# A change to a kernel

A Trainium2 kernel in Tile for eight cores. Each change is traced through the code before it is run; then its result is given, and at the end why.

## The inputs

From the reference program:

~~~python
kernel_name = 'mk_xattn_ffn_d1_seqx_r2_36c7b2'
~~~

The reference program's inputs, by name, type and shape, before any split over the cores:

~~~text
x: bfloat16 [32, 100, 512]
ctx_1024: bfloat16 [32, 722, 512]
L0_xattn_WQ: bfloat16 [512, 512]
L0_xattn_WK: bfloat16 [512, 512]
L0_xattn_WV: bfloat16 [512, 512]
L0_xattn_Wfc: bfloat16 [512, 512]
L0_xattn_bfc: bfloat16 [512]
L0_ffn_gate_w: bfloat16 [16, 512]
L0_ffn_Wg: bfloat16 [16, 1024, 512]
L0_ffn_Wu: bfloat16 [16, 1024, 512]
L0_ffn_Wd: bfloat16 [16, 512, 1024]
L0_ffn_Ws_g: bfloat16 [1024, 512]
L0_ffn_Ws_u: bfloat16 [1024, 512]
L0_ffn_Ws_d: bfloat16 [512, 1024]
~~~

## The kernel

This version passes the check below.

~~~python
import concourse.bass as bass
import concourse.tile as tile
from concourse import mybir
from concourse.masks import make_identity
BF = mybir.dt.bfloat16
F32 = mybir.dt.float32
ALU = mybir.AluOpType
ACT = mybir.ActivationFunctionType
AX = mybir.AxisListType.X
P = 128
NB = 4
T = 100
D = 512
DC = D // P
H = 16
DK = 32
E = 16
EL = 2
F = 1024
FC = F // P
CAP = 12
NT = NB * T
R = 8
SL = NB * CAP
NEG = -1e30
GROUP = [list(range(8))]
SEGS = [(0, 0, 0, 12, 0), (1, 0, 12, 4, 0), (1, 1, 0, 8, 4), (2, 1, 8, 8, 0), (2, 2, 0, 4, 8), (3, 2, 4, 12, 0)]
BLOCKS = {0: [0], 1: [0, 1], 2: [1, 2], 3: [2]}
def input_shard_spec():
    ax = ("core_a", "core_b", "hbm")
    return {
        "x": (ax, None, None),
        "ctx_1024": (ax, None, None),
        "L0_ffn_Wg": (ax, None, None),
        "L0_ffn_Wu": (ax, None, None),
        "L0_ffn_Wd": (ax, None, None),
    }
def kernel(tc, ins, outs):
    nc = tc.nc
    out = outs[0]
    x, ctx = ins["x"], ins["ctx_1024"]
    from contextlib import ExitStack
    es = ExitStack()
    with es:
        cp = es.enter_context(tc.tile_pool(name="const", bufs=1))
        wp = es.enter_context(tc.tile_pool(name="wts", bufs=1))
        ap = es.enter_context(tc.tile_pool(name="acts", bufs=1))
        sp = es.enter_context(tc.tile_pool(name="small", bufs=4))
        tp = es.enter_context(tc.tile_pool(name="tmp", bufs=3))
        att = ExitStack()
        aw = att.enter_context(tc.tile_pool(name="att", bufs=1))
        at = att.enter_context(tc.tile_pool(name="attmp", bufs=2))
        pp = es.enter_context(tc.tile_pool(name="ps", bufs=3, space=bass.MemoryType.PSUM))
        def ps(tag, shape, dt=F32):
            return pp.tile(shape, dt, name="ps_" + tag, tag=tag, bufs={"s": 2, "t": 2, "m": 2, "d": 2}[tag])
        xt = aw.tile([T, NB, D], BF, name="xt")
        ct = aw.tile([T, NB, D], BF, name="ct")
        bfc = cp.tile([T, D], BF, name="bfc")
        gw = cp.tile([E, D], BF, name="gw")
        nc.sync.dma_start(out=ct[:], in_=ctx[:, 0:T, :].rearrange("b t d -> t b d"))
        for b in range(0, NB, 2):
            nc.scalar.dma_start(out=xt[:, b:b + 2, :], in_=x[b:b + 2, :, :].rearrange("b t d -> t b d"))
        nc.scalar.dma_start(out=bfc[:], in_=ins["L0_xattn_bfc"][:].unsqueeze(0).to_broadcast([T, D]))
        nc.scalar.dma_start(out=gw[:], in_=ins["L0_ffn_gate_w"][:, :])
        def wload(name, src, rows, cols, wp=wp):
            t = wp.tile([P, cols // P, rows], BF, name=name)
            nc.sync.dma_start_transpose(out=t[:], in_=src)
            return t
        wk = wload("wk", ins["L0_xattn_WK"][:, :], D, D, aw)
        wv = wload("wv", ins["L0_xattn_WV"][:, :], D, D, aw)
        wq = wload("wq", ins["L0_xattn_WQ"][:, :], D, D, aw)
        wfc = wload("wfc", ins["L0_xattn_Wfc"][:, :], D, D, aw)
        wsg = wload("wsg", ins["L0_ffn_Ws_g"][:, :], F, D)
        wsu = wload("wsu", ins["L0_ffn_Ws_u"][:, :], F, D)
        wsd = wload("wsd", ins["L0_ffn_Ws_d"][:, :], D, F)
        wg, wu, wd = [], [], []
        for e in range(EL):
            wg.append(wload("wg%d" % e, ins["L0_ffn_Wg"][e, :, :], F, D))
            wu.append(wload("wu%d" % e, ins["L0_ffn_Wu"][e, :, :], F, D))
        for e in range(EL):
            wd.append(wload("wd%d" % e, ins["L0_ffn_Wd"][e, :, :], D, F))
        ident = cp.tile([P, P], BF, name="ident")
        make_identity(nc, ident[:])
        mask = cp.tile([T, 4, T], BF, name="mask")
        nc.gpsimd.memset(mask[:], 0.0)
        nc.gpsimd.affine_select(out=mask[:], in_=mask[:], compare_op=ALU.is_ge, fill=NEG, base=0,
                                pattern=[[0, 4], [-1, T]], channel_multiplier=1)
        nhalf = cp.tile([T, NB], F32, name="nhalf")
        nc.vector.memset(nhalf[:], -0.5)
        onesP = cp.tile([P, T], F32, name="onesP")
        nc.vector.memset(onesP[:], 1.0)
        def stats(src, mv):
            st = sp.tile([T, 6], F32, name="st")
            nc.vector.bn_stats(st[:], src)
            nc.vector.bn_aggr(mv, st[:])
        def rstd_of(var, n):
            r = sp.tile([T, n], F32, name="rstd%d" % n)
            nc.vector.tensor_scalar(r[:], var, 1e-5, None, op0=ALU.add)
            nc.gpsimd.tensor_tensor(r[:], r[:], nhalf[:, :n], op=ALU.pow)
            return r
        kz = aw.tile([P, DC, 4, NT], BF, name="kz")
        for o in range(DC):
            (nc.vector if o < 2 else nc.gpsimd).memset(kz[:, o, :, :].bitcast(F32), 0.0)
        va = aw.tile([T, NB, H, DK + 1], BF, name="va")
        nc.gpsimd.memset(va[:, :, :, DK:DK + 1], 1.0)
        qT = aw.tile([P, DC, NT], BF, name="qT")
        xT = aw.tile([P, DC, NT], BF, name="xT")
        cT = aw.tile([P, DC, NT], BF, name="cT")
        for b in range(NB):
            pc = ps("t", [P, DC, T], BF)
            for c in range(DC):
                nc.tensor.transpose(pc[:, c, :], ct[:, b, c * P:(c + 1) * P], ident[:T, :T])
            nc.scalar.copy(cT[:, :, b * T:(b + 1) * T], pc[:])
        mv1 = cp.tile([T, NB, 2], F32, name="mv1")
        for b in range(NB):
            stats(xt[:, b, :], mv1[:, b, :])
        rs1 = rstd_of(mv1[:, :, 1], NB)
        for o in range(DC):
            pk = ps("m", [P, NT])
            for c in range(DC):
                nc.tensor.matmul(pk[:], wk[:, c, o * P:(o + 1) * P], cT[:, c, :], start=c == 0, stop=c == DC - 1)
            for i in range(4):
                s = slice(32 * i, 32 * i + 32)
                if i % 2:
                    nc.scalar.copy(kz[s, o, i, :], pk[s, :])
                else:
                    nc.vector.tensor_copy(kz[s, o, i, :], pk[s, :])
        def st_v(b):
            pv = ps("d", [T, D])
            for c in range(DC):
                nc.tensor.matmul(pv[:], cT[:, c, b * T:(b + 1) * T], wv[:, c, :], start=c == 0, stop=c == DC - 1)
            nc.scalar.copy(va[:, b, :, 0:DK], pv[:].rearrange("p (h k) -> p h k", k=DK))
        st_v(0)
        st_v(1)
        for b in range(NB):
            xn = at.tile([T, D], BF, name="xn")
            nc.vector.tensor_scalar(xn[:], xt[:, b, :], mv1[:, b, 0:1], rs1[:, b:b + 1],
                                    op0=ALU.subtract, op1=ALU.mult)
            px = ps("t", [P, DC, T], BF)
            for c in range(DC):
                nc.tensor.transpose(px[:, c, :], xn[:, c * P:(c + 1) * P], ident[:T, :T])
            nc.vector.tensor_copy(xT[:, :, b * T:(b + 1) * T], px[:])
        for o in range(DC):
            pq = ps("m", [P, NT])
            for c in range(DC):
                nc.tensor.matmul(pq[:], wq[:, c, o * P:(o + 1) * P], xT[:, c, :], start=c == 0, stop=c == DC - 1)
            nc.scalar.mul(qT[:, o, :], pq[:], DK ** -0.5)
        identf = cp.tile([P, P], F32, name="identf")
        make_identity(nc, identf[:])
        xb = aw.tile([T, NB, D], F32, name="xb")
        for b in range(NB):
            nc.gpsimd.tensor_tensor(xb[:, b, :], xt[:, b, :], bfc[:], op=ALU.add)
        gwT = cp.tile([P, DC, E], F32, name="gwT")
        gsum = cp.tile([T, E], F32, name="gsum")
        x1 = ap.tile([T, NB, D], F32, name="x1")
        hh = ap.tile([T, NB, D], BF, name="hh")
        hT = ap.tile([P, DC, NT], BF, name="hT")
        lg = ap.tile([T, NB, E], F32, name="lg")
        pex, pTs, yns, yTs, zs, rsb = {}, {}, {}, {}, {}, {}
        def st_a(b, o):
            bs = slice(b * T, (b + 1) * T)
            if o == 0:
                pex[b] = at.tile([T, H, T], BF, name="pex")
            s_ps = ps("s", [T, 4, T])
            nc.tensor.matmul(s_ps[:], ident[:T, :T], mask[:], start=True, stop=False)
            nc.tensor.matmul(s_ps[:], qT[:, o, bs], kz[:, o, :, bs], start=False, stop=True)
            nm = sp.tile([T, 4], F32, name="nm")
            nc.vector.tensor_reduce(nm[:], s_ps[:], axis=AX, op=ALU.max, negate=True)
            for i in range(4):
                nc.scalar.activation(pex[b][:, 4 * o + i, :], s_ps[:, i, :], ACT.Exp, bias=nm[:, i:i + 1])
        def st_b(b, g):
            if g == 0:
                pTs[b] = at.tile([T, H, T], BF, name="pT")
            pt = ps("t", [T, 8, T], BF)
            for h in range(8):
                nc.tensor.transpose(pt[:, h, :], pex[b][:, 8 * g + h, :], ident[:T, :T])
            nc.vector.tensor_copy(pTs[b][:, 8 * g:8 * g + 8, :], pt[:])
        def st_c(b, g):
            if g == 0:
                yns[b] = at.tile([T, H, DK], BF, name="yn")
            py = ps("m", [T, 8, DK + 1])
            for h in range(8):
                nc.tensor.matmul(py[:, h, :], pTs[b][:, 8 * g + h, :], va[:, b, 8 * g + h, :], start=True, stop=True)
            ri = sp.tile([T, 8], F32, name="ri")
            nc.vector.reciprocal(ri[:], py[:, :, DK])
            nc.vector.tensor_tensor(yns[b][:, 8 * g:8 * g + 8, :], py[:, :, 0:DK],
                                    ri[:].unsqueeze(2).to_broadcast([T, 8, DK]), op=ALU.mult)
        def st_d0(b):
            pyT = ps("d", [P, DC, T], BF)
            ynf = yns[b][:].rearrange("p h k -> p (h k)")
            for c in range(DC):
                nc.tensor.transpose(pyT[:, c, :], ynf[:, c * P:(c + 1) * P], ident[:T, :T])
            yTs[b] = at.tile([P, DC, T], BF, name="yT")
            nc.scalar.copy(yTs[b][:], pyT[:])
        def st_d1(b):
            bs = slice(b * T, (b + 1) * T)
            pf = ps("d", [T, D])
            for c in range(DC):
                nc.tensor.matmul(pf[:], yTs[b][:, c, :], wfc[:, c, :], start=c == 0, stop=c == DC - 1)
            nc.vector.tensor_tensor(x1[:, b, :], pf[:], xb[:, b, :], op=ALU.add)
            mv = sp.tile([T, 2], F32, name="mv")
            stats(x1[:, b, :], mv[:])
            r = rstd_of(mv[:, 1:2], 1)
            pxT = ps("d", [P, DC, T])
            for c in range(DC):
                nc.tensor.transpose(pxT[:, c, :], x1[:, b, c * P:(c + 1) * P], identf[:T, :T])
            x1T = at.tile([P, DC, T], F32, name="x1T")
            nc.scalar.copy(x1T[:], pxT[:])
            nb = sp.tile([T, 1], F32, name="nb")
            nc.vector.scalar_tensor_tensor(nb[:], mv[:, 0:1], -1.0, r[:], op0=ALU.mult, op1=ALU.mult)
            nc.scalar.activation(hh[:, b, :], x1[:, b, :], ACT.Identity, bias=nb[:], scale=r[:])
            zs[b], rsb[b] = x1T, (r, nb)
        def st_e(b):
            bs = slice(b * T, (b + 1) * T)
            pgl = ps("d", [T, E])
            for c in range(DC):
                nc.tensor.matmul(pgl[:], zs[b][:, c, :], gwT[:, c, :], start=c == 0, stop=c == DC - 1)
            r, nb = rsb[b]
            gm = sp.tile([T, E], F32, name="gm")
            nc.vector.tensor_scalar(gm[:], gsum[:], nb[:], None, op0=ALU.mult)
            nc.vector.scalar_tensor_tensor(lg[:, b, :], pgl[:], r[:], gm[:], op0=ALU.mult, op1=ALU.add)
            ph = ps("d", [P, DC, T], BF)
            for c in range(DC):
                nc.tensor.transpose(ph[:, c, :], hh[:, b, c * P:(c + 1) * P], ident[:T, :T])
            nc.scalar.copy(hT[:, :, bs], ph[:])
        def st_g():
            pg = ps("t", [P, DC, E], BF)
            for c in range(DC):
                nc.tensor.transpose(pg[:, c, :], gw[:, c * P:(c + 1) * P], ident[:E, :E])
            nc.vector.tensor_copy(gwT[:], pg[:])
            pg = ps("m", [T, E])
            for c in range(DC):
                nc.tensor.matmul(pg[:], onesP[:], gwT[:, c, :], start=c == 0, stop=c == DC - 1)
            nc.vector.tensor_copy(gsum[:], pg[:])
        st_a(0, 0)
        st_a(0, 1)
        steps = {}
        for b in range(NB):
            h = 2 * b
            for off, fn in ((0, lambda b=b: (st_a(b, 0), st_a(b, 1))), (1, lambda b=b: (st_a(b, 2), st_a(b, 3))),
                            (1, lambda b=b: st_b(b, 0)), (2, lambda b=b: (st_c(b, 0), st_b(b, 1))),
                            (3, lambda b=b: (st_c(b, 1), st_d0(b))), (4, lambda b=b: st_d1(b)),
                            (5, lambda b=b: st_e(b))):
                steps.setdefault(h + off, []).append((off, fn))
        steps[0] = []
        steps[1].append((0, lambda: st_v(2)))
        steps[1].append((0, lambda: st_v(3)))
        steps[2].append((2, st_g))
        for h in sorted(steps):
            for off, fn in sorted(steps[h], key=lambda p: -p[0]):
                fn()
        ones = cp.tile([NB * E, T], F32, name="ones")
        nc.gpsimd.memset(ones[:], 1.0)
        jv = cp.tile([T, CAP], F32, name="jv")
        nc.gpsimd.iota(jv[:], pattern=[[1, CAP]], base=1, channel_multiplier=0, allow_small_or_imprecise_dtypes=True)
        wmat = ap.tile([T, NB, 2, EL, R, 16], BF, name="wmat")
        nc.gpsimd.memset(wmat[:].rearrange("p b k e r i -> p (b k e r i)").bitcast(F32), 0.0)
        m = sp.tile([T, NB], F32, name="m")
        nc.vector.tensor_reduce(m[:], lg[:], axis=AX, op=ALU.max)
        nc.vector.tensor_tensor(lg[:], lg[:], m[:].unsqueeze(2).to_broadcast([T, NB, E]), op=ALU.subtract)
        ex = ap.tile([T, NB, E], F32, name="ex")
        nc.scalar.activation(ex[:], lg[:], ACT.Exp)
        sm = sp.tile([T, NB], F32, name="sm")
        nc.vector.tensor_reduce(sm[:], ex[:], axis=AX, op=ALU.add)
        rs = sp.tile([T, NB], F32, name="rs")
        nc.vector.reciprocal(rs[:], sm[:])
        sc = ap.tile([T, NB, E], F32, name="sc")
        nc.vector.tensor_tensor(sc[:], ex[:], rs[:].unsqueeze(2).to_broadcast([T, NB, E]), op=ALU.mult)
        NE = NB * E
        pst = ps("m", [NE, T])
        nc.tensor.transpose(pst[:], sc[:].rearrange("p b e -> p (b e)"), identf[:T, :T])
        scT = ap.tile([NE, T], F32, name="scT")
        nc.vector.tensor_copy(scT[:], pst[:])
        m8a = sp.tile([NE, 8], F32, name="m8a")
        nc.vector.max(m8a[:], scT[:])
        sc2 = ap.tile([NE, T], F32, name="sc2")
        nc.vector.match_replace(sc2[:], m8a[:], scT[:], -1.0)
        m8b = sp.tile([NE, 8], F32, name="m8b")
        nc.vector.max(m8b[:], sc2[:])
        maskT = ap.tile([NE, T], F32, name="maskT")
        nc.vector.tensor_scalar(maskT[:], scT[:], m8b[:, 3:4], None, op0=ALU.is_ge)
        posT = ap.tile([NE, T], F32, name="posT")
        nc.vector.tensor_tensor_scan(posT[:], ones[:], maskT[:], 0.0, op0=ALU.mult, op1=ALU.add)
        mposT = ap.tile([NE, T], BF, name="mposT")
        nc.vector.tensor_tensor(mposT[:], posT[:], maskT[:], op=ALU.mult)
        pmp = ps("m", [T, NE], BF)
        nc.tensor.transpose(pmp[:], mposT[:], ident[:NE, :NE])
        mpos = ap.tile([T, NB, E], F32, name="mpos")
        nc.vector.tensor_copy(mpos[:].rearrange("p b e -> p (b e)"), pmp[:])
        oh = ap.tile([T, NB, E, CAP], BF, name="oh")
        for b in range(NB):
            nc.vector.tensor_tensor(oh[:, b, :, :], mpos[:, b, :].unsqueeze(2).to_broadcast([T, E, CAP]),
                                    jv[:].unsqueeze(1).to_broadcast([T, E, CAP]), op=ALU.is_equal)
        snd = ap.tile([P, R, EL, DC, NB, CAP], BF, name="snd")
        rcv = ap.tile([P, R, EL, DC, SL], BF, name="rcv")
        for b in range(NB):
            for c2 in range(2):
                pd = ps("t", [P, 2, E * CAP])
                for c in range(2):
                    cc_ = 2 * c2 + c
                    nc.tensor.matmul(pd[:, c, :], hh[:, b, cc_ * P:(cc_ + 1) * P],
                                     oh[:, b, :, :].rearrange("p e j -> p (e j)"), start=True, stop=True)
                dst = snd[:, :, :, 2 * c2:2 * c2 + 2, b, :].rearrange("p s e c j -> p c (s e) j")
                src = pd[:].rearrange("p c (s j) -> p c s j", j=CAP)
                if c2:
                    nc.scalar.copy(dst, src)
                else:
                    nc.vector.tensor_copy(dst, src)
        att.close()
        fp = es.enter_context(tc.tile_pool(name="ffn", bufs=1))
        eos = [fp.tile([P, EL, D], BF, name="eos%d" % k) for k in range(3)]
        eor = [fp.tile([P, EL, D], BF, name="eor%d" % k) for k in range(3)]
        fin = [fp.tile([T, D], BF, name="fin%d" % b) for b in range(NB)]
        gat = [fp.tile([T, R, D], BF, name="gat%d" % b) for b in range(NB)]
        shared = [rcv[:].rearrange("p r e c s -> p r (e c s)")] + [t[:] for t in eor] + [t[:] for t in gat]
        with tc.collective(replica_groups=GROUP, shared_outs=shared, sems=8) as cc:
            sem = list(cc.sems)
            inc = cc.remote_dma_broadcast_einops(
                rcv[:].rearrange("p r e c s -> p r (e c s)"), snd[:].rearrange("p r e c b j -> p r (e c b j)"),
                remote_sem=sem[0], rearrange="R p S f -> S p R f")
            cc.wait_inc(sem[0], 16, acquire=[rcv[:]])
            wT = ap.tile([P, EL, 6, T], BF, name="wT")
            blk = {}
            n = 0
            for b in range(NB):
                for kk, k in enumerate(BLOCKS[b]):
                    blk[(b, k)] = n
                    n += 1
            for (b, k, i0, ni, j0) in SEGS:
                kk = BLOCKS[b].index(k)
                for e in range(EL):
                    nc.gpsimd.tensor_tensor(
                        wmat[:, b, kk, e, :, i0:i0 + ni],
                        oh[:, b, :, j0:j0 + ni].rearrange("p (r e) j -> p e r j", e=EL)[:, e, :, :],
                        sc[:, b, :].rearrange("p (r e) -> p e r", e=EL)[:, e, :].unsqueeze(2).to_broadcast([T, R, ni]),
                        op=ALU.mult)
            def ffn_up(wgt, wut, rhs_of, n, hdst, split):
                for f in range(FC):
                    fs = slice(f * P, (f + 1) * P)
                    g_ps, u_ps = ps("s", [P, n]), ps("m", [P, n])
                    for c in range(DC):
                        nc.tensor.matmul(g_ps[:], wgt[:, c, fs], rhs_of(c), start=c == 0, stop=c == DC - 1)
                    for c in range(DC):
                        nc.tensor.matmul(u_ps[:], wut[:, c, fs], rhs_of(c), start=c == 0, stop=c == DC - 1)
                    ga = tp.tile([P, NT], BF, name="ga")
                    nc.scalar.activation(ga[:, :n], g_ps[:], ACT.Gelu)
                    if split:
                        nc.vector.tensor_tensor(
                            hdst[:, f, :, :, :].rearrange("p k r i -> p r k i"),
                            ga[:, :n].rearrange("p (r k i) -> p r k i", r=R, k=3),
                            u_ps[:].rearrange("p (r k i) -> p r k i", r=R, k=3), op=ALU.mult)
                    else:
                        nc.vector.tensor_tensor(hdst[:, f, :], ga[:, :n], u_ps[:], op=ALU.mult)
            hs = fp.tile([P, FC, NT], BF, name="hs")
            ffn_up(wsg, wsu, lambda c: hT[:, c, :], NT, hs, False)
            for e in range(EL):
                pw = ps("t", [P, 6, T], BF)
                for (b, k), n in blk.items():
                    kk = BLOCKS[b].index(k)
                    nc.tensor.transpose(pw[:, n, :], wmat[:, b, kk, e, :, :].rearrange("p r i -> p (r i)"), ident[:T, :T])
                nc.vector.tensor_copy(wT[:, e, :, :], pw[:])
            def shared_down(b, po, stop):
                for f in range(FC):
                    nc.tensor.matmul(po[:], hs[:, f, b * T:(b + 1) * T], wsd[:, f, :], start=f == 0, stop=stop and f == FC - 1)
            for b in range(2):
                po = ps("t", [T, D])
                shared_down(b, po, True)
                nc.vector.tensor_tensor(x1[:, b, :], po[:], x1[:, b, :], op=ALU.add)
            he = [fp.tile([P, FC, 3, R, 16], BF, name="he%d" % e) for e in range(EL)]
            for e in range(EL):
                ffn_up(wg[e], wu[e], lambda c: rcv[:, :, e, c, :], R * SL, he[e], True)
            for k in range(3):
                for e in range(EL):
                    pe2 = ps("t", [P, D])
                    for f in range(FC):
                        nc.tensor.matmul(pe2[:], he[e][:, f, k, :, :].rearrange("p r i -> p (r i)"), wd[e][:, f, :],
                                         start=f == 0, stop=f == FC - 1)
                    if e:
                        nc.scalar.copy(eos[k][:, e, :], pe2[:])
                    else:
                        nc.vector.tensor_copy(eos[k][:, e, :], pe2[:])
                cc.remote_dma_broadcast_einops(
                    eor[k][:].rearrange("p e d -> p (e d)"), eos[k][:].rearrange("p e d -> p (e d)"),
                    remote_sem=sem[1 + k], rearrange="R (S p) f -> S (R p) f")
                cc.wait_inc(sem[1 + k], 16, acquire=[eor[k][:]])
            ov = out.rearrange("(r b) t d -> b t r d", b=NB)
            pos = {}
            for b in (2, 3):
                pos[b] = ps("s", [T, D])
                shared_down(b, pos[b], False)
            for b in range(NB):
                if b < 2:
                    pos[b] = ps("m", [T, D])
                last = (BLOCKS[b][-1], EL - 1)
                first = (BLOCKS[b][0], 0)
                for k in BLOCKS[b]:
                    for e in range(EL):
                        nc.tensor.matmul(pos[b][:], wT[:, e, blk[(b, k)], :], eor[k][:, e, :],
                                         start=b < 2 and (k, e) == first, stop=(k, e) == last)
                nc.vector.tensor_tensor(fin[b][:], pos[b][:], x1[:, b, :], op=ALU.add)
                cc.remote_dma_broadcast_einops(gat[b][:], fin[b][:], remote_sem=sem[4 + b], repeat="R p f -> S p R f")
                cc.wait_inc(sem[4 + b], 16, acquire=[gat[b][:]])
                nc.sync.dma_start(out=ov[b], in_=gat[b][:])
~~~

## The check

Each version is built for the chip and then run in the instruction-level simulator with its race detector on. The run must end, and the outputs must be finite and agree with the reference within bounds. A version can fail by a data race, a semaphore race, a deadlock, NaN or inf, wrong values, a read of memory that it has not written, or a refusal by the build. The simulator fills memory that was never written with NaN and refuses most reads of bytes that still belong to an earlier tile. Tile gives a tile its slot at its first write; tiles of one tag take their slots in the order in which the code first writes them, while other ready work may be reordered; a deadlock over slots is found when the kernel is built. The race detector takes semaphore waits and drains, with what follows from them, as order. Queue order serves between TensorE's matmuls and transposes, except in the row-tile case below; on another engine it does not order a compute instruction's write after an earlier compute instruction's read, whatever the distance. It also counts as data races, when nothing orders them, two engines on one PSUM bank and 32-partition quadrant, reads included; two matmuls from different row tiles of one tiling mode into one bank and quadrant; and two Pool instructions in which different Q7 cores both read or both write the same 16 partitions, the cores being counted from each operand's start partition. A wait on an engine's compute instruction covers its earlier compute instructions. Most reads of SBUF or PSUM bytes last written under another tensor's name are refused, padding included.

## Change 1, to the kernel above

~~~diff
--- before.py
+++ after.py
@@ -58,17 +58,17 @@
         bfc = cp.tile([T, D], BF, name="bfc")
         gw = cp.tile([E, D], BF, name="gw")
         nc.sync.dma_start(out=ct[:], in_=ctx[:, 0:T, :].rearrange("b t d -> t b d"))
-        for b in range(0, NB, 2):
-            nc.scalar.dma_start(out=xt[:, b:b + 2, :], in_=x[b:b + 2, :, :].rearrange("b t d -> t b d"))
-        nc.scalar.dma_start(out=bfc[:], in_=ins["L0_xattn_bfc"][:].unsqueeze(0).to_broadcast([T, D]))
-        nc.scalar.dma_start(out=gw[:], in_=ins["L0_ffn_gate_w"][:, :])
+        nc.scalar.dma_start(out=xt[:, 0:2, :], in_=x[0:2, :, :].rearrange("b t d -> t b d"))
         def wload(name, src, rows, cols, wp=wp):
             t = wp.tile([P, cols // P, rows], BF, name=name)
             nc.sync.dma_start_transpose(out=t[:], in_=src)
             return t
         wk = wload("wk", ins["L0_xattn_WK"][:, :], D, D, aw)
+        nc.sync.dma_start(out=xt[:, 2:4, :], in_=x[2:4, :, :].rearrange("b t d -> t b d"))
         wv = wload("wv", ins["L0_xattn_WV"][:, :], D, D, aw)
         wq = wload("wq", ins["L0_xattn_WQ"][:, :], D, D, aw)
+        nc.scalar.dma_start(out=bfc[:], in_=ins["L0_xattn_bfc"][:].unsqueeze(0).to_broadcast([T, D]))
+        nc.scalar.dma_start(out=gw[:], in_=ins["L0_ffn_gate_w"][:, :])
         wfc = wload("wfc", ins["L0_xattn_Wfc"][:, :], D, D, aw)
         wsg = wload("wsg", ins["L0_ffn_Ws_g"][:, :], F, D)
         wsu = wload("wsu", ins["L0_ffn_Ws_u"][:, :], F, D)
@@ -79,6 +79,8 @@
             wu.append(wload("wu%d" % e, ins["L0_ffn_Wu"][e, :, :], F, D))
         for e in range(EL):
             wd.append(wload("wd%d" % e, ins["L0_ffn_Wd"][e, :, :], D, F))
+        zero = cp.tile([P, D], BF, name="zero")
+        nc.vector.memset(zero[:].bitcast(F32), 0.0)
         ident = cp.tile([P, P], BF, name="ident")
         make_identity(nc, ident[:])
         mask = cp.tile([T, 4, T], BF, name="mask")
@@ -98,19 +100,28 @@
             nc.vector.tensor_scalar(r[:], var, 1e-5, None, op0=ALU.add)
             nc.gpsimd.tensor_tensor(r[:], r[:], nhalf[:, :n], op=ALU.pow)
             return r
+        man = ExitStack()
+        man.enter_context(tc.manual_schedule(engines={mybir.EngineType.PE}))
         kz = aw.tile([P, DC, 4, NT], BF, name="kz")
         for o in range(DC):
             (nc.vector if o < 2 else nc.gpsimd).memset(kz[:, o, :, :].bitcast(F32), 0.0)
         va = aw.tile([T, NB, H, DK + 1], BF, name="va")
         nc.gpsimd.memset(va[:, :, :, DK:DK + 1], 1.0)
+        kT = aw.tile([P, DC, NT], BF, name="kT")
         qT = aw.tile([P, DC, NT], BF, name="qT")
         xT = aw.tile([P, DC, NT], BF, name="xT")
         cT = aw.tile([P, DC, NT], BF, name="cT")
+        def warm(n):
+            pz = ps("s", [P, D])
+            for _ in range(n):
+                nc.tensor.matmul(pz[:], zero[:, 0:P], zero[:], start=True, stop=True)
+        warm(7)
         for b in range(NB):
             pc = ps("t", [P, DC, T], BF)
             for c in range(DC):
                 nc.tensor.transpose(pc[:, c, :], ct[:, b, c * P:(c + 1) * P], ident[:T, :T])
-            nc.scalar.copy(cT[:, :, b * T:(b + 1) * T], pc[:])
+            (nc.scalar.copy if b % 2 else nc.vector.tensor_copy)(cT[:, :, b * T:(b + 1) * T], pc[:])
+        warm(2)
         mv1 = cp.tile([T, NB, 2], F32, name="mv1")
         for b in range(NB):
             stats(xt[:, b, :], mv1[:, b, :])
@@ -119,12 +130,10 @@
             pk = ps("m", [P, NT])
             for c in range(DC):
                 nc.tensor.matmul(pk[:], wk[:, c, o * P:(o + 1) * P], cT[:, c, :], start=c == 0, stop=c == DC - 1)
+            nc.scalar.copy(kT[:, o, :], pk[:])
             for i in range(4):
                 s = slice(32 * i, 32 * i + 32)
-                if i % 2:
-                    nc.scalar.copy(kz[s, o, i, :], pk[s, :])
-                else:
-                    nc.vector.tensor_copy(kz[s, o, i, :], pk[s, :])
+                nc.vector.tensor_copy(kz[s, o, i, :], kT[s, o, :])
         def st_v(b):
             pv = ps("d", [T, D])
             for c in range(DC):
@@ -147,12 +156,11 @@
             nc.scalar.mul(qT[:, o, :], pq[:], DK ** -0.5)
         identf = cp.tile([P, P], F32, name="identf")
         make_identity(nc, identf[:])
-        xb = aw.tile([T, NB, D], F32, name="xb")
-        for b in range(NB):
-            nc.gpsimd.tensor_tensor(xb[:, b, :], xt[:, b, :], bfc[:], op=ALU.add)
+        x1 = ap.tile([T, NB, D], F32, name="x1")
+        for b in range(NB):
+            nc.gpsimd.tensor_tensor(x1[:, b, :], xt[:, b, :], bfc[:], op=ALU.add)
         gwT = cp.tile([P, DC, E], F32, name="gwT")
         gsum = cp.tile([T, E], F32, name="gsum")
-        x1 = ap.tile([T, NB, D], F32, name="x1")
         hh = ap.tile([T, NB, D], BF, name="hh")
         hT = ap.tile([P, DC, NT], BF, name="hT")
         lg = ap.tile([T, NB, E], F32, name="lg")
@@ -192,26 +200,25 @@
                 nc.tensor.transpose(pyT[:, c, :], ynf[:, c * P:(c + 1) * P], ident[:T, :T])
             yTs[b] = at.tile([P, DC, T], BF, name="yT")
             nc.scalar.copy(yTs[b][:], pyT[:])
-        def st_d1(b):
-            bs = slice(b * T, (b + 1) * T)
+        def st_fc(b):
             pf = ps("d", [T, D])
             for c in range(DC):
                 nc.tensor.matmul(pf[:], yTs[b][:, c, :], wfc[:, c, :], start=c == 0, stop=c == DC - 1)
-            nc.vector.tensor_tensor(x1[:, b, :], pf[:], xb[:, b, :], op=ALU.add)
+            nc.vector.tensor_tensor(x1[:, b, :], pf[:], x1[:, b, :], op=ALU.add)
             mv = sp.tile([T, 2], F32, name="mv")
             stats(x1[:, b, :], mv[:])
             r = rstd_of(mv[:, 1:2], 1)
-            pxT = ps("d", [P, DC, T])
-            for c in range(DC):
-                nc.tensor.transpose(pxT[:, c, :], x1[:, b, c * P:(c + 1) * P], identf[:T, :T])
-            x1T = at.tile([P, DC, T], F32, name="x1T")
-            nc.scalar.copy(x1T[:], pxT[:])
             nb = sp.tile([T, 1], F32, name="nb")
             nc.vector.scalar_tensor_tensor(nb[:], mv[:, 0:1], -1.0, r[:], op0=ALU.mult, op1=ALU.mult)
             nc.scalar.activation(hh[:, b, :], x1[:, b, :], ACT.Identity, bias=nb[:], scale=r[:])
-            zs[b], rsb[b] = x1T, (r, nb)
-        def st_e(b):
-            bs = slice(b * T, (b + 1) * T)
+            rsb[b] = r, nb
+        def st_x1T(b):
+            pxT = ps("d", [P, DC, T])
+            for c in range(DC):
+                nc.tensor.transpose(pxT[:, c, :], x1[:, b, c * P:(c + 1) * P], identf[:T, :T])
+            zs[b] = at.tile([P, DC, T], F32, name="x1T")
+            nc.scalar.copy(zs[b][:], pxT[:])
+        def st_lg(b):
             pgl = ps("d", [T, E])
             for c in range(DC):
                 nc.tensor.matmul(pgl[:], zs[b][:, c, :], gwT[:, c, :], start=c == 0, stop=c == DC - 1)
@@ -219,10 +226,11 @@
             gm = sp.tile([T, E], F32, name="gm")
             nc.vector.tensor_scalar(gm[:], gsum[:], nb[:], None, op0=ALU.mult)
             nc.vector.scalar_tensor_tensor(lg[:, b, :], pgl[:], r[:], gm[:], op0=ALU.mult, op1=ALU.add)
+        def st_hT(b):
             ph = ps("d", [P, DC, T], BF)
             for c in range(DC):
                 nc.tensor.transpose(ph[:, c, :], hh[:, b, c * P:(c + 1) * P], ident[:T, :T])
-            nc.scalar.copy(hT[:, :, bs], ph[:])
+            nc.scalar.copy(hT[:, :, b * T:(b + 1) * T], ph[:])
         def st_g():
             pg = ps("t", [P, DC, E], BF)
             for c in range(DC):
@@ -232,23 +240,58 @@
             for c in range(DC):
                 nc.tensor.matmul(pg[:], onesP[:], gwT[:, c, :], start=c == 0, stop=c == DC - 1)
             nc.vector.tensor_copy(gsum[:], pg[:])
-        st_a(0, 0)
-        st_a(0, 1)
-        steps = {}
-        for b in range(NB):
-            h = 2 * b
-            for off, fn in ((0, lambda b=b: (st_a(b, 0), st_a(b, 1))), (1, lambda b=b: (st_a(b, 2), st_a(b, 3))),
-                            (1, lambda b=b: st_b(b, 0)), (2, lambda b=b: (st_c(b, 0), st_b(b, 1))),
-                            (3, lambda b=b: (st_c(b, 1), st_d0(b))), (4, lambda b=b: st_d1(b)),
-                            (5, lambda b=b: st_e(b))):
-                steps.setdefault(h + off, []).append((off, fn))
-        steps[0] = []
-        steps[1].append((0, lambda: st_v(2)))
-        steps[1].append((0, lambda: st_v(3)))
-        steps[2].append((2, st_g))
-        for h in sorted(steps):
-            for off, fn in sorted(steps[h], key=lambda p: -p[0]):
-                fn()
+        hs = ap.tile([P, FC, NT], BF, name="hs")
+        def sh_up(pair, f):
+            n = 2 * T
+            ts = slice(pair * n, pair * n + n)
+            fs = slice(f * P, (f + 1) * P)
+            g_ps, u_ps = ps("s", [P, n]), ps("m", [P, n])
+            for c in range(DC):
+                nc.tensor.matmul(g_ps[:], wsg[:, c, fs], hT[:, c, ts], start=c == 0, stop=c == DC - 1)
+            for c in range(DC):
+                nc.tensor.matmul(u_ps[:], wsu[:, c, fs], hT[:, c, ts], start=c == 0, stop=c == DC - 1)
+            ga = tp.tile([P, NT], BF, name="ga")
+            nc.scalar.activation(ga[:, :n], g_ps[:], ACT.Gelu)
+            nc.vector.tensor_tensor(hs[:, f, ts], ga[:, :n], u_ps[:], op=ALU.mult)
+        fill = iter(range(FC))
+        def filler(n=1):
+            for _ in range(n):
+                f = next(fill, None)
+                if f is not None:
+                    sh_up(0, f)
+        NU = 2 * NB
+        for k in range(NU + 4):
+            if k < NU:
+                st_a(k // 2, 2 * (k % 2))
+                st_a(k // 2, 2 * (k % 2) + 1)
+            if k < 2:
+                st_v(2 + k)
+            if k == 2:
+                st_g()
+            b, odd = divmod(k - 4, 2)
+            if b >= 0 and not odd:
+                st_fc(b)
+                if k >= NU:
+                    filler()
+            if 0 <= k - 2 < NU:
+                st_c((k - 2) // 2, k % 2)
+            if b >= 0 and odd:
+                st_x1T(b)
+                if k >= NU:
+                    filler()
+                st_lg(b)
+            if 0 <= k - 1 < NU:
+                st_b((k - 1) // 2, (k - 1) % 2)
+            if b >= 0 and odd:
+                if k >= NU:
+                    filler()
+                st_hT(b)
+            if k % 2 and 0 <= (k - 3) // 2 < NB and k >= 3:
+                st_d0((k - 3) // 2)
+                if k >= NU:
+                    filler()
+        filler(FC)
+        man.close()
         ones = cp.tile([NB * E, T], F32, name="ones")
         nc.gpsimd.memset(ones[:], 1.0)
         jv = cp.tile([T, CAP], F32, name="jv")
@@ -351,8 +394,8 @@
                             u_ps[:].rearrange("p (r k i) -> p r k i", r=R, k=3), op=ALU.mult)
                     else:
                         nc.vector.tensor_tensor(hdst[:, f, :], ga[:, :n], u_ps[:], op=ALU.mult)
-            hs = fp.tile([P, FC, NT], BF, name="hs")
-            ffn_up(wsg, wsu, lambda c: hT[:, c, :], NT, hs, False)
+            for f in range(FC):
+                sh_up(1, f)
             for e in range(EL):
                 pw = ps("t", [P, 6, T], BF)
                 for (b, k), n in blk.items():
~~~

### Trace

**1. The diff, hunk by hunk.**
- Loads: `xt[:, 0:2, :]` stays on the scalar queue. `xt[:, 2:4, :]` moves to sync between two transposing loads. `bfc` and `gw` are issued later.
- New const tile `zero`, [128, 512] BF, memset through an F32 view.
- `man` opens `tc.manual_schedule` for PE. New `kT` in `att`. `warm(n)` writes tag "s". The `cT` evacuation alternates Vector and Scalar.
- K: `pk` goes to `kT` by Scalar, then `kT` to `kz` by Vector.
- `xb` goes. GpSimd writes xt + bfc into `x1`.
- `st_d1` splits into `st_fc` and `st_x1T`, `st_e` into `st_lg` and `st_hT`.
- `hs` moves from `ffn` to `acts`. `sh_up(pair, f)` and `filler` are new, and the schedule loop is replaced.
- In the collective, eight `sh_up(1, f)` calls replace one `ffn_up`.

**2. Loads.** x[0:2] and x[2:4] cover all four batches, and each DMA has matching [100, 2, 512] views. Does a plain copy among SP transposes break transpose exclusivity? All transposes still come from SP, so there is one transposing stream; the Trainium skill's page "DMA: Bandwidth & Descriptors" says a transpose beside ordinary DMAs needs nothing. `bfc` is first read at the `x1` add and `gw` in `st_g`, both later in the code, so both have writers.

**3. `zero` and `warm`.** The memset covers 256 F32 words, that is all 1024 bytes per partition, under the name `zero`. The matmul has K=128, M=128, N=512: 2048 bytes, one bank. Both operands are BF in SBUF, written before the first read. Each matmul has `start=True, stop=True`, so repeats overwrite zeros. `pz` is never read, so could its slot stay held? Its release depends on its accessors alone, which are PE writes. warm(7) takes s0, warm(2) takes s1, and st_a(0,0) takes s0 after seven finished accesses. The later writers with K=100 or K=128 span the whole array from row 0, so no other row tile enters that bank. Closed.

**4. K path.** `kT[:, o, :]` is written whole by `nc.scalar.copy` (128 × 400). For i = 0..3, Vector copies `kT[s, o, :]` to `kz[s, o, i, :]`; input and output both start at partition 32i, so the operands are legal. Are the other quadrants zero? The memset of `kz[:, o, :, :]` precedes in code on overlapping bytes, so Tile orders it, whether Vector (o<2) or GpSimd (o≥2) does it. The value is rounded to bf16 once, as before, since the second copy is exact. Only Scalar now reads `pk`, so two reading engines no longer meet on that bank.

**5. `x1` in place.** GpSimd reads `xt` and `bfc`, both SBUF, and writes F32 `x1[:, b, :]`. `st_fc` then does `x1 = pf + x1` on Vector, with one PSUM input and output equal to the SBUF input at the same addresses, element for element. No other reader of the sum without pf exists: `xb` was read only in `st_d1`. Stats, `hh` and `st_x1T` all come after in code.

**6. The loop, k = 0..11.**
- k=0: st_a(0,0), st_a(0,1), st_v(2).
- k=1: st_a(0,2), st_a(0,3), st_v(3), st_b(0,0), which reads heads 0..7 written at k=0. The test for `st_d0` also needs k≥3, so nothing there.
- k=2: st_a(1,0..1), st_g, st_c(0,0) reading `pT` heads 0..7 from k=1, st_b(0,1).
- k=3: st_a(1,2..3), st_c(0,1), st_b(1,0), then st_d0(0), by which time `yn[0]` is full.
- k=4: st_fc(0) reads `yT[0]` from k=3.
- k=5: st_x1T(0), st_c(1,1), with the real order st_c, st_x1T, st_lg(0), st_b(2,0), st_hT(0), st_d0(1). `gwT` and `gsum` date from k=2, and `rsb[0]` from k=4.
- k=8: st_fc(2), filler, st_c(3,0), st_b(3,1).
- k=9: st_c(3,1), st_x1T(2), filler, st_lg(2), filler, st_hT(2), st_d0(3), filler.
- k=10: st_fc(3), filler. k=11: st_x1T(3), filler, st_lg(3), filler, st_hT(3).

All four batches get each stage. No dictionary key is read before its writer.

**7. Filler.** Seven calls run in the loop (1+3+1+2), and `filler(FC)` draws the eighth and then None. `sh_up(0, f)` reads `hT[:, :, 0:200]`, written at k=5 and k=7, before k=8. `sh_up(1, f)` reads columns 200..399, from k=9 and k=11. Together they write every `hs[:, f, 0:400]`. `shared_down` reads 100b..100b+99, covered. `ga` is written and read over the same first 200 columns.

**8. Does PE in code order lock over slots?** For each tag, are the last accesses of the tile two back already earlier in code?
- `pex[b]`: written from k=2b, last read at 2b+2; its slot is taken again at 2b+4.
- `pT[b]`: from 2b+1 to 2b+3; again at 2b+5.
- `yn[b]`: 2b+2 to 2b+3; again at 2b+6. `yT[b]`: 2b+3 to 2b+4; again at 2b+7.
- `x1T` lives within one k.
- `rstd1` and `nb`: 2b+4 to 2b+5 with four slots.
- PSUM: each "s", "t", "m", "d" tile is evacuated inside the function that wrote it. `sh_up` holds one "s" and one "m", both consumed before it ends.

Code order is therefore a complete schedule, and fixing PE to it adds no edge backwards. `man.close()` comes before `att.close()`. The body of `manual_schedule` is not printed; the verdict does not guess at it.

**9. Space.** Bytes per partition while `att` is open: const 5856, wts 73728, acts 45032, att 54400, attmp 21696, tmp 2400, small about 1700. The sum is about 204.8 thousand bytes against about 212,800 (about 208 KiB), so roughly 8 KB remain. In the ffn phase `fp` needs 61440 without `hs`, less than the 76096 that `att` and `attmp` gave back. It fits.

**10. Other engines.** Could Exp and Gelu mixing give a wrong table? The ScalarE page of the Trainium skill says the compiler back end puts a load before each activation that needs one, so only time is lost. The new GpSimd adds start at partition 0 in all operands, so each Q7 core keeps its own partitions. No semaphore in the collective changed: sem[0], sem[1+k] and sem[4+b] still wait for 16 with the same sends, and `hs` is not a shared output.

**11. Weighing.** No fault was followed to a failure. The riskiest new access is `sh_up(0, f)` reading `hT` before all batches are done; `if k >= NU` closes it, since st_hT(1) stands at k=7. What remains is the fixed PE order, for which the slot lifetimes of step 8 leave a feasible schedule. The forecast is a pass.

Verdict before the run: it passes the check (chance of passing: 88 in 100).

### Result

The version passed the check.

## Why change 1 passed

A near version was refused by the build:

~~~text
ValueError: Not enough space for pool "attmp" with 23.1875 kb per partition, max_allocated=0 in MemoryType.SB. There was 20.78125 kb per partition left
Pool allocated at kernel.py:59
~~~

From that version to this one:

~~~diff
--- before.py
+++ after.py
@@ -143,5 +143,5 @@
         st_v(1)
         for b in range(NB):
-            xn = at.tile([T, D], BF, name="xn", bufs=4)
+            xn = at.tile([T, D], BF, name="xn")
             nc.vector.tensor_scalar(xn[:], xt[:, b, :], mv1[:, b, 0:1], rs1[:, b:b + 1],
                                     op0=ALU.subtract, op1=ALU.mult)
@@ -157,10 +157,9 @@
         identf = cp.tile([P, P], F32, name="identf")
         make_identity(nc, identf[:])
-        xb = aw.tile([T, NB, D], F32, name="xb")
-        for b in range(NB):
-            nc.gpsimd.tensor_tensor(xb[:, b, :], xt[:, b, :], bfc[:], op=ALU.add)
+        x1 = ap.tile([T, NB, D], F32, name="x1")
+        for b in range(NB):
+            nc.gpsimd.tensor_tensor(x1[:, b, :], xt[:, b, :], bfc[:], op=ALU.add)
         gwT = cp.tile([P, DC, E], F32, name="gwT")
         gsum = cp.tile([T, E], F32, name="gsum")
-        x1 = ap.tile([T, NB, D], F32, name="x1")
         hh = ap.tile([T, NB, D], BF, name="hh")
         hT = ap.tile([P, DC, NT], BF, name="hT")
@@ -206,5 +205,5 @@
             for c in range(DC):
                 nc.tensor.matmul(pf[:], yTs[b][:, c, :], wfc[:, c, :], start=c == 0, stop=c == DC - 1)
-            nc.vector.tensor_tensor(x1[:, b, :], pf[:], xb[:, b, :], op=ALU.add)
+            nc.vector.tensor_tensor(x1[:, b, :], pf[:], x1[:, b, :], op=ALU.add)
             mv = sp.tile([T, 2], F32, name="mv")
             stats(x1[:, b, :], mv[:])
~~~

The change could most easily have broken on SBUF space: it adds `zero` and `kT`, and moves `hs` (6400 bytes) into `acts`, which is open together with `att` and `attmp`. The line that keeps it in is `nc.gpsimd.tensor_tensor(x1[:, b, :], xt[:, b, :], bfc[:], op=ALU.add)`: the residual goes into `x1`, so `att` holds no F32 `xb` of 4 × 512 × 4 = 8192 bytes (8 KiB).

The near version kept `xb` and gave `xn` four slots. Its message asks 23.1875 KiB for `attmp` with 20.78125 left, 2.40625 short. Two fewer `xn` slots save 2 × 1024 bytes, giving 21.1875 KiB (21696 bytes), still 0.40625 KiB too much. Removing `xb` raises the room to 28.78125 KiB, so about 7.59 KiB stay free. Dropping `xb` alone would have fitted even four slots (not run).

The in-place add in `st_fc` is sound because its output and SBUF input are the same elements, and stats, `hh` and `st_x1T` read `x1` only afterwards. The deciding rule, that a pool must fit in the remaining bytes per partition, comes from the message.

On a chip. No chip run of this version is shown, and a pass in the simulator leaves that open.

The trace in hindsight. The forecast was right. Step 9 decided it: its `attmp` of 21696 bytes agrees exactly with the near version's 23.1875 KiB less two `xn` slots, and its "roughly 8 KB remain" agrees with 28.78125 − 21.1875 = 7.59 KiB. Step 5 covers the in-place `x1`.

Step 8 is false in one clause: "each "s", "t", "m", "d" tile is evacuated inside the function that wrote it". `warm` writes `pz` in tag "s" and nothing ever reads it, as step 3 had said; the slot is freed by its PE writes alone, so the conclusion stands.

Step 8 left the body of `manual_schedule` open; the pass settles that the builder accepted this PE order without a slot deadlock.

To carry over. When a change moves or adds tiles in pools that are open at the same time, add up each pool in bytes times its slots, and check whether a full-size temporary can be formed directly in its final tile with no later reader of the old value.
